# A change to a kernel

A Trainium2 kernel in raw Bass. Each change is traced through the code before it is run; then its result is given, and at the end why.

## The inputs

The reference program's inputs, by name, type and shape:

~~~text
L0_attn_x: float32 [2, 2048, 256]
L0_attn_qkv_w: float32 [256, 768]
L0_attn_qkv_b: float32 [768]
L0_attn_out_w: float32 [256, 256]
L0_attn_out_b: float32 [256]
L0_ffn_g1: float32 [256]
L0_ffn_be1: float32 [256]
L0_ffn_mix_w: float32 [256, 256]
L0_ffn_mix_b: float32 [256]
L0_ffn_g2: float32 [256]
L0_ffn_be2: float32 [256]
L0_ffn_router_w: float32 [256, 8]
L0_ffn_w1: float32 [8, 256, 1024]
L0_ffn_b1: float32 [8, 1024]
L0_ffn_w2: float32 [8, 1024, 256]
L0_ffn_b2: float32 [8, 256]
~~~

## The kernel

This version passes the check below. Parts that the changes do not touch are left out, as marked.

~~~python
import concourse.bass as bass
from concourse import mybir
from contextlib import ExitStack
F32 = mybir.dt.float32
BF16 = mybir.dt.bfloat16
I32 = mybir.dt.int32
U32 = mybir.dt.uint32
ALU = mybir.AluOpType
ACT = mybir.ActivationFunctionType
AX = mybir.AxisListType
B, S, D = 2, 2048, 256
H, HD = 16, 16
E, F = 8, 1024
P = 128
BH = B * H
T = B * S
NT = T // P
KT = S // P
QC = S // 512
KC = D // P
GT = 4
GROUPS = NT // GT
PARTS = 3
Q_ORDER = (0, 0, 0, 1, 1, 2)
K_ORDER = (0, 1, 2, 0, 1, 0)
ROWS = HD * len(Q_ORDER)
ROWS_M = ROWS + PARTS
EPS = 1e-5
GAP = 110.0
QUAD = 4
UNITS = H // QUAD
REGION = T + P
ROW = D + 2
TILES = 71
EARLY = 36
EARLY_GROUPS = GROUPS - 2
# ... lines 37 to 40 left out
    def sb(self, name, shape, dtype):
        return self.stack.enter_context(self.nc.sbuf_tensor(name, shape, dtype))
    def ps(self, name, shape, dtype=F32):
        return self.stack.enter_context(self.nc.psum_tensor(name, shape, dtype))
    def sem(self, name):
        return self.stack.enter_context(self.nc.semaphore(name))
class Chain:
    def __init__(self, engine, sem, base=0):
        self.engine, self.sem, self.base, self.n = engine, sem, base, 0
# ... lines 50 to 53 left out
def project(nc, dram, keep, hi_all):
    with ExitStack() as stack:
        m = Mem(nc, stack)
        lines = E * F // P
        slot_words = 2 * S
        room = keep["w1_place"]
        raw = m.sb("qkv_raw", [P, KC + 1, H * 3 * HD], F32)
        trig = m.sb("trig", [P, 2, H, HD // 2], F32)
        trig_q = m.sb("trig_q", [P, 2, H, HD // 2], F32)
        rot_a = m.sb("rot_a", [P, KC + 1, H, HD // 2], F32)
        rot_b = m.sb("rot_b", [P, KC + 1, H, HD // 2], F32)
        w_qk = m.sb("w_qk", [P, KC + 1, 4, P], F32)
        w_v = m.sb("w_v", [P, KC + 1, D], F32)
        bias_qk = m.sb("bias_qk", [P, 4], F32)
        b_in = m.sb("b_in", [P, P], F32)
        XT = 4
# ... lines 70 to 77 stand in the diff
        select = m.sb("select", [P, KC, 4, 32], BF16)
        key_sum = m.sb("key_sum", [P, KC, GROUPS], F32)
        mean = m.sb("bd_mean", [P, B, KC], F32)
        key_mean = m.sb("bd_key_mean", [P, B, KC, 32], BF16)
        longest_in = m.sb("bd_longest_in", [P, GROUPS], F32)
        longest = m.sb("bd_longest", [P, B], F32)
        q_norm = m.sb("bd_q_norm", [P, B, 512], F32)
        bound = m.sb("bd_bound", [P, B, 512], F32)
        spread = m.sb("bd_spread", [P, B, 512], F32)
        negmid = m.sb("bd_negmid", [P, B, 512], BF16)
        zeros = m.sb("bd_zeros", [BH, (PARTS - 1) * S], BF16)
# ... lines 89 to 92 left out
        warm = m.sb("warm", [P, 2], F32)
# ... lines 94 to 103 left out
        filled = m.sem("pj_filled")
# ... lines 105 to 119 left out
        mid_ready = m.sem("pj_mid_ready")
        lo_ready = m.sem("pj_lo_ready")
        q_squared = m.sem("pj_q_squared")
        k_squared = m.sem("pj_k_squared")
        v_ready = m.sem("pj_v_ready")
        normed = m.sem("bd_normed")
        norms_read = m.sem("bd_norms_read")
        step = m.sem("bd_step")
        longest_ready = m.sem("bd_longest_ready")
        mean_ready = m.sem("bd_mean_ready")
        averaged = m.sem("bd_averaged")
        bound_ready = m.sem("bd_bound_ready")
        negmid_ready = m.sem("bd_negmid_ready")
        mean_read = m.sem("bd_mean_read")
        narrow_ready = m.sem("bd_narrow_ready")
        counted = m.sem("bd_counted")
        stored = [m.sem(f"pj_stored{i}") for i in range(4)]
        stored_mid = m.sem("bd_stored_mid")
        x_rows = dram["x"].rearrange("b s c -> (b s) c")
        identity, v_all = keep["identity"], keep["v_all"]
        V_EARLY = QC
        def tokens(g):
            return slice(g * 512, (g + 1) * 512)
        with nc.Block() as block:
            @block.sync
            def _(sp):
                def load_x(g):
                    if g >= 2:
                        sp.wait_ge(x_turned, KC * (g - 1))
                    sp.dma_start(x_in[:, g % 2, :, :], x_rows[tokens(g), :].rearrange("(a p) n -> p a n", p=P)
                                 ).then_inc(loaded_x[g % 2], 16)
                def store_parts(g):
                    b, c = g // QC, g % QC
                    for ft in range(4):
                        sp.wait_ge(lo_ready, 4 * g + ft + 1)
                        rows = slice(b * D + (ft % 2) * P, b * D + (ft % 2) * P + P)
                        cols = slice(c * 512, (c + 1) * 512)
# ... lines 157 to 163 stand in the diff
                        sp.dma_start(dram["negmax"][b * H:(b + 1) * H, 0, c * 512:(c + 1) * 512],
                                     negmid[32 * c:32 * c + H, b, :]).then_inc(stored_mid, 16)
                sp.dma_start(trig[:, :, :, :].rearrange("p t h j -> p (t h j)"),
                             dram["trig"].partition_broadcast(P)).then_inc(loaded_trig, 16)
                sp.dma_start(raw[:, 0:KC, :], dram["qkv_w"].rearrange("(s p) n -> p s n", p=P)).then_inc(loaded_w, 16)
                load_x(0)
                sp.dma_start(raw[:, KC, :], dram["qkv_b"].partition_broadcast(P)).then_inc(loaded_b, 16)
                load_x(1)
                sp.wait_ge(zeroed, 2)
                sp.dma_start(b_in[0:lines, :], dram["b1"].rearrange("e (c p) -> (e c) p", p=P)).then_inc(loaded_b1, 16)
                sp.wait_ge(zeros_ready, 1)
                sp.dma_start(dram["negmax"][:, 1:, :].rearrange("h t n -> h (t n)"), zeros[:, :]
                             ).then_inc(stored_mid, 16)
# ... lines 177 to 190 stand in the diff
                    sp.wait_ge(stored[ft], 32 * GROUPS)
                sp.wait_ge(stored_mid, 16 * (1 + B * QC))
            @block.gpsimd
            def _(pool):
                g_ = nc.gpsimd
                for tile in (keep["identity"], keep["identity16"]):
                    g_.memset(tile[:, :], 0.0).then_inc(filled, 1)
                pool.wait_ge(filled, 2)
                for tile in (keep["identity"], keep["identity16"]):
                    g_.affine_select(out=tile[:, :], in_=tile[:, :], compare_op=ALU.not_equal, fill=1.0,
                                     base=0, pattern=[[-1, P]], channel_multiplier=1).then_inc(identity_ready, 1)
                g_.memset(zeros[:, :].bitcast(U32), 0).then_inc(zeros_ready, 1)
                g_.memset(select[:, :, :, :], 1.0).then_inc(filled, 1)
                for kc in range(KC):
                    pool.wait_ge(filled, 2 * kc + 3)
                    g_.affine_select(out=select[:, kc, :, :], in_=select[:, kc, :, :], compare_op=ALU.is_ge,
                                     fill=0.0, base=P * kc, pattern=[[0, 4], [-HD, 32]], channel_multiplier=1
                                     ).then_inc(filled, 1)
                    pool.wait_ge(filled, 2 * kc + 4)
# ... lines 210 to 218 stand in the diff
                        if g >= 2:
                            pool.wait_ge(normed, g - 1)
                        hi = hi_all[:, ft, tokens(g)]
# ... lines 222 to 228 stand in the diff
                    square(1)
                    for ft in range(1, 4):
                        take_lowest(ft)
            @block.scalar
# ... lines 233 to 238 stand in the diff
                def take_hi(g, ft):
                    act.wait_ge(qk_done, 4 * g + ft + 1)
                    total = key_sum[:, ft - 2, g:g + 1] if ft >= 2 else None
                    nc.scalar.activation(hi_all[:, ft, tokens(g)], p_qk[ft][:, :], ACT.Identity,
# ... lines 243 to 251 stand in the diff
                        act.wait_ge(normed, g - 1)
                    nc.scalar.activation(squares[:, g % 2, ft, :], hi_all[:, ft, tokens(g)], ACT.Square
                                         ).then_inc(k_squared, 1)
                def root(b):
                    act.wait_ge(longest_ready, b + 1)
                    nc.scalar.activation(bound[:, b, :], q_norm[:, b, :], ACT.Sqrt, scale=longest[:, b:b + 1]
                                         ).then_inc(bound_ready, 1)
                for g in range(2):
                    for kc in range(KC):
                        copy_xT(g, kc)
                act.wait_ge(bias_ready, 1)
                for g in range(GROUPS):
                    if g == QC + 2:
# ... lines 265 to 275 left out
                    if g + 2 < GROUPS:
# ... lines 277 to 279 left out
            def _(dve):
                v = nc.vector
                steps = Chain(dve, rot_step)
                v.memset(warm[:, :], 1.0).then_inc(zeroed, 1)
# ... lines 284 to 292 left out
                for n, table in enumerate((trig_q, trig)):
                    cos = table[:, 0, :, :].unsqueeze(1).broadcast_to([P, KC + 1, H, HD // 2])
                    sin = table[:, 1, :, :].unsqueeze(1).broadcast_to([P, KC + 1, H, HD // 2])
# ... lines 296 to 300 left out
                    steps.then(v.tensor_tensor(out[:, :, :, 0:8], rot_a[:, :, :, :], rot_b[:, :, :, :], ALU.subtract))
# ... lines 302 to 313 left out
                def take_rest(g, ft):
# ... lines 315 to 317 left out
                    v.scalar_tensor_tensor(rest[:, ft, :], p_qk[ft][:, :], bias_qk[:, ft:ft + 1],
                                           hi_all[:, ft, tokens(g)], ALU.add, ALU.subtract).then_inc(rest_ready, 1)
                def add_v(g, i):
                    b, c = g // QC, g % QC
                    dve.wait_ge(v_done, 2 * g + i + 1)
                    dst = v_all[:, b * H:(b + 1) * H, 4 * c + 2 * i:4 * c + 2 * i + 2, :]
                    v.tensor_tensor(dst.rearrange("p h a w -> p a h w"),
                                    p_v[i][:, :, :].rearrange("p a (h w) -> p a h w", w=HD),
                                    w_v[:, KC, :].rearrange("p (h w) -> p h w", w=HD).unsqueeze(1)
                                    .broadcast_to([P, 2, H, HD]), ALU.add).then_inc(v_ready, 1)
                def read_norms(g):
                    b, c = g // QC, g % QC
# ... lines 330 to 333 left out
                def find_longest(b):
                    dve.wait_ge(norms_read, 2 * QC * (b + 1))
                    v.tensor_reduce(longest[:, b:b + 1], longest_in[:, b * QC:(b + 1) * QC], AX.X, ALU.max
                                    ).then_inc(longest_ready, 1)
                    bounding.then(v.tensor_reduce(mean[:, b, :], key_sum[:, :, b * QC:(b + 1) * QC], AX.X, ALU.add))
                    bounding.then(v.tensor_scalar(mean[:, b, :], mean[:, b, :], -0.5 / S, None, ALU.mult))
# ... lines 340 to 354 left out
                for g in range(GROUPS):
# ... lines 356 to 359 left out
                    if g == QC + 1:
# ... lines 361 to 363 left out
                    if g == QC + 2:
                        set_middle(0)
                    if g + 2 < GROUPS:
# ... lines 367 to 373 left out
                read_norms(GROUPS - 1)
# ... lines 375 to 390 left out
            def _(pe):
# ... lines 392 to 423 left out
                def take_norms(g):
                    turns = min(g + 3, GROUPS)
# ... lines 426 to 430 left out
                    pe.wait_ge(k_squared, 2 * g + 2)
                    for out, first in ((p_x[0], 2), (p_x[1], 0)):
                        for kc in range(KC):
                            last = nc.tensor.matmul(out[:, :], select[:, kc, :, :].rearrange("p r h -> p (r h)"),
                                                    squares[:, g % 2, first + kc, :],
                                                    start=(kc == 0), stop=(kc == KC - 1))
                    last.then_inc(normed, 1)
                def average(b):
# ... lines 439 to 441 left out
                    else:
                        pe.wait_ge(rest_ready, 4 * GROUPS)
                    for kc in range(KC):
                        for c in range(QC):
                            last = nc.tensor.matmul(p_mean[b][32 * c:32 * c + 32, :], key_mean[:, b, kc, :],
                                                    hi_all[:, kc, tokens(b * QC + c)],
# ... lines 448 to 458 left out
                pe.wait_ge(filled, 7)
                for g in range(GROUPS):
# ... lines 461 to 468 left out
                    if g + 2 < GROUPS:
                        turn_x(g + 2)
                    if g == QC + 1:
# ... lines 472 to 476 left out
                take_norms(GROUPS - 1)
# ... lines 478 to 485 left out
def quad(q):
    slot = (q + 1) % UNITS
    return slice(slot * QUAD, (slot + 1) * QUAD)
def load_head(engine, dram, bh, q_rows, k_rows, loaded):
    for n, (part_q, part_k) in enumerate(zip(Q_ORDER, K_ORDER)):
        rows = slice(n * HD, (n + 1) * HD)
        engine.dma_start(q_rows[rows, :], dram["qk"][0][part_q, bass.ds(bh * HD, HD), :]).then_inc(loaded, 16)
        engine.dma_start(k_rows[rows, :], dram["qk"][1][part_k, bass.ds(bh * HD, HD), :]).then_inc(loaded, 16)
def maxima(nc, dram, keep):
    with ExitStack() as stack:
        m = Mem(nc, stack)
        q_rows = m.sb("mx_q", [P, S], BF16)
        k_rows = m.sb("mx_k", [P, S], BF16)
        negmax = m.sb("mx_negmax", [P, KT], F32)
# ... lines 500 to 502 left out
        parts = columns[:, 0:PARTS * KT].rearrange("p (t a) -> p t a", t=PARTS)
        turned = m.sb("mx_turned", [PARTS * KT, P], BF16)
        p_s = [m.ps(f"mx_s{i}", [P, S]) for i in range(2)]
# ... lines 506 to 512 left out
        stored = m.sem("mx_stored")
        p_turn = p_s[0][:, 0:P // 2].bitcast(BF16)
        with nc.Block() as block:
            @block.sync
            def _(sp):
                wide = sp.value_load(keep["wide"][0:1, 0:1], min_val=0, max_val=P)
                with sp.If(wide > 0):
                    sp.sem_inc(stored, 16)
                    sp.sem_inc(parts_turned, 1)
                    with sp.Fori(0, BH) as bh:
                        sp.wait_ge(parts_turned, bh + 1)
                        load_head(sp, dram, bh, q_rows, k_rows, loaded)
                        sp.wait_ge(row_ready, bh + 1)
# ... lines 526 to 531 stand in the diff
                with pe.If(wide > 0):
                    with pe.Fori(0, BH) as bh:
                        pe.wait_ge(loaded, (bh + 1) * (16 * 12))
                        for qt in range(KT):
                            if qt >= 2:
                                pe.wait_ge(reduced, bh * KT + qt - 1)
                            for c in range(QC):
                                last = nc.tensor.matmul(p_s[qt % 2][:, c * 512:(c + 1) * 512],
                                                        q_rows[0:ROWS, qt * P:(qt + 1) * P],
                                                        k_rows[0:ROWS, c * 512:(c + 1) * 512], start=True, stop=True)
# ... lines 542 to 547 left out
            def _(dve):
                wide = dve.value_load(keep["wide"][0:1, 0:1], min_val=0, max_val=P)
                with dve.If(wide > 0):
                    nc.vector.memset(columns[:, :], 0.0)
                    with dve.Fori(0, BH) as bh:
                        steps = Chain(dve, split, bh * 4)
                        for qt in range(KT):
                            dve.wait_ge(scored, bh * KT + qt + 1)
                            nc.vector.tensor_reduce(negmax[:, qt:qt + 1], p_s[qt % 2][:, :], AX.X, ALU.max, negate=True
# ... lines 557 to 559 left out
                        steps.then(nc.vector.tensor_copy(parts[:, 0, :], negmax[:, :]))
                        steps.then(nc.vector.tensor_tensor(rest1[:, :], negmax[:, :], parts[:, 0, :], ALU.subtract))
                        steps.then(nc.vector.tensor_copy(parts[:, 1, :], rest1[:, :]))
                        steps.then(nc.vector.tensor_tensor(rest2[:, :], rest1[:, :], parts[:, 1, :], ALU.subtract))
                        nc.vector.tensor_copy(parts[:, 2, :], rest2[:, :]).then_inc(parts_ready, 1)
                        dve.wait_ge(parts_turned, bh + 2)
                        dve.wait_ge(stored, bh * 16 + 16)
                        nc.vector.tensor_copy(turned[:, :], p_turn[0:PARTS * KT, :]).then_inc(row_ready, 1)
# ... lines 568 to 590 left out
def norm_factors(dve, steps, w):
# ... lines 592 to 594 left out
    steps.then(dve.tensor_tensor(w["apart"], stats[:, :, 1], stats[:, :, 4], ALU.subtract))
# ... lines 596 to 599 left out
def layer_norm(dve, steps, out, inp, w):
    norm_scale(dve, steps, inp, w)
    for a in range(GT):
        last = dve.tensor_scalar(out[:, a, :], inp[:, a, :], w["rstd"][:, a:a + 1], w["shift"][:, a:a + 1],
                                 ALU.mult, ALU.add)
    steps.then(last)
def norm_scratch(m, name, tiles=GT):
    w = {"stats": m.sb(name + "_stats", [P, tiles, 6], F32),
         "bits": m.sb(name + "_bits", [P, tiles], I32)}
# ... lines 609 to 619 stand in the diff
    NG = KT * QUAD // PAIR
    RING = 6
    NB = UNITS * NG
    NR = UNITS * KT
    LEAD = 2 * KT
    FIRST = (2, 0, 1)
    JOBS = 10
    OUT_AT = {14: (0, 0), 16: (0, 2), 18: (1, 0), 20: (1, 2)}
    NORM_AT = {48: 0, 52: 1}
    MIX_AT = {56: (0, 0), 58: (0, 2), 60: (1, 0), 62: (1, 2)}
    SENT_AT = {80: 0, 84: 1}
    ROUTER_AT = {88: 0, 90: 4}
    COUNT_AT = 118
    assert NB % RING == 2 and NB % BUFFERS == 2
    with ExitStack() as stack:
        m = Mem(nc, stack)
        k_rows = keep["k_rows"]
# ... lines 637 to 644 stand in the diff
        heads_T = m.sb("at_heads_T", [P, KC, 512], F32)
        p_s = [m.ps(f"at_s{i}", [P, PAIR * 512]) for i in range(BUFFERS)]
        p_o = m.ps("at_po", [P, 512])
        small = m.ps("at_small", [P, 512])
        out_w = m.sb("rt_out_w", [P, KC, D], F32)
        mix_w = m.sb("rt_mix_w", [P, KC, D], F32)
        router_w = m.sb("rt_router_w", [P, KC, E], F32)
        rows = {n: m.sb("rt_" + n, [P, D], F32) for n in ("out_b", "g1", "be1", "mix_b", "g2", "be2")}
        x_in = m.sb("rt_x_in", [P, GT, D], F32)
# ... lines 654 to 669 left out
        place = m.sb("rt_place", [P, GT, E], F32)
# ... lines 671 to 675 left out
        lower = m.sb("rt_lower", [P, P], BF16)
# ... lines 677 to 690 left out
        room = keep["place"]
        at_quad, at_v, at_probs = 2 * S, 2 * S * UNITS, 2 * S * UNITS + probs_at
        w1_at = [at_v + BH * KT * HD // 2, at_v + BH * KT * HD // 2 + KC * F, 0]
        w1_now = [room[:, a:a + KC * F].rearrange("p (s n) -> p s n", s=KC) for a in w1_at]
        hT = room[:, KC * F:2 * KC * F].rearrange("p (u s n) -> p u s n", u=2, s=FC)
        w2 = room[:, at_quad:at_quad + E * FC * D].rearrange("p (e s n) -> p e s n", e=E, s=FC)
        b2 = room[:, at_probs:at_probs + E * D].rearrange("p (e n) -> p e n", e=E)
        xT_at = at_probs + E * D
        xT = room[:, xT_at:xT_at + 2 * KC * P].rearrange("p (u s n) -> p u s n", u=2, s=KC)
        y_at = xT_at + 2 * KC * P
        y = room[:, y_at:y_at + 2 * D].rearrange("p (u n) -> p u n", u=2)
        biased = room[:, y_at + 2 * D:y_at + 3 * D]
        rows_now = v_one[0][:, :, :, :].rearrange("p h a w -> p (h a w)")[:, 0:XR * ROW].rearrange("p (r n) -> p r n", r=XR)
# ... lines 704 to 710 stand in the diff
        scored = m.sem("at_scored")
        exp_done = m.sem("at_exp_done")
        weighed = m.sem("at_weighed")
        o_copied = m.sem("at_o_copied")
        den_ready = m.sem("at_den_ready")
        o_normed = m.sem("at_o_normed")
        repacked = [m.sem(f"at_repacked{u}") for u in range(2)]
        small_done = m.sem("at_small_done")
        small_read = m.sem("at_small_read")
# ... lines 720 to 743 left out
        final = room[:, at_quad:at_quad + NT * D].rearrange("p (a n) -> p a n", a=NT)
# ... lines 745 to 749 left out
        stored = m.sem("cb_stored")
# ... lines 751 to 771 left out
        LAST = GROUPS - 1
# ... lines 773 to 789 left out
            if g < 4:
                return {2: (0,), 3: (1,)}.get(g, ())
            return (g // PAIR,) if g % PAIR else ()
        def spread(name):
            return rows[name][:, :].unsqueeze(1).broadcast_to([P, GT, D])
        def first_job(i):
            return (i - 1) * JOBS
        with nc.Block() as block:
# ... lines 798 to 813 stand in the diff
                    i, q = unit // UNITS, unit % UNITS
                    sp.wait_ge(o_normed, unit + 1)
                    if i:
                        sp.wait_ge(small_done, (i - 1) * JOBS + 2)
                    for h in range(QUAD):
                        row = (q % 2) * QUAD * HD + h * HD
                        sp.dma_start(heads_T[row:row + HD, q // 2, :], o_sb[q % 2][2 * HD * h:2 * HD * h + HD, :]
                                     ).then_inc(repacked[q % 2], 16)
                def load_x(i):
                    sp.wait_ge(x_biased, i + 1)
                    sp.dma_start(x_in[:, :, :], x_rows[bass.ds(i * 512, 512), :].rearrange("(a p) n -> p a n", p=P)
                                 ).then_inc(loaded_x, 16)
                def keep_sum(i):
                    sp.wait_ge(kept, i + 2)
# ... lines 828 to 834 stand in the diff
                                 ).then_inc(loaded_k[q], 16)
                    if q == 1:
                        load_q(0, 0, 1, 1)
                for dst, src in ((out_w, "out_w"), (mix_w, "mix_w"), (router_w, "router_w")):
                    sp.dma_start(dst[:, :, :], dram[src].rearrange("(s p) n -> p s n", p=P)).then_inc(loaded_w, 16)
                for name in rows:
                    sp.dma_start(rows[name][:, :], dram[name].partition_broadcast(P)).then_inc(loaded_w, 16)
                for q in range(2, UNITS):
                    load_q(0, 0, q, q)
                    repack(q - 2)
                load_x(0)
                for c in range(1, QC):
                    for q in range(UNITS):
                        load_q(0, c, q, c * UNITS + q)
# ... lines 849 to 851 left out
                for q in range(UNITS):
                    sp.wait_ge(scored, 2 * NG + (QC - 1) * NB + (q + 1) * NG)
                    load_k(sp, dram, keep, 1, q)
                    load_q(1, 0, q, QC * UNITS + q)
                    repack(QC * UNITS + q - 2)
                load_x(QC)
                keep_sum(QC - 1)
# ... lines 859 to 861 left out
                def load_rows(i, r):
                    row = sp.value_load(keep["tile_row"][0:1, bass.ds(i, 1)], min_val=0, max_val=E * REGION - P)
                    if not (isinstance(i, int) and i < XR):
                        sp.wait_ge(added, i * 16 - XR * 16 + 16)
                    sp.dma_start(rows_now[:, r, :], dram["rows_in"][bass.ds(row, P), :]).then_inc(loaded_rows[r], 16)
                def load_w1(i, u):
                    e = sp.value_load(keep["tile_expert"][0:1, bass.ds(i, 1)], min_val=0, max_val=E - 1)
                    src = dram["w1"][bass.ds(e, 1), :, :].rearrange("o (s p) n -> p (o s) n", p=P)
                    if not (isinstance(i, int) and i < W1_RING):
                        sp.wait_ge(hidden, i * 2 - W1_RING * 2 + 2)
                    sp.dma_start(w1_now[u][:, :, :], src).then_inc(loaded_w1[u], 16)
                sp.wait_ge(v_copied, QC * UNITS)
                load_w2(E - 2)
                load_w2(E - 1)
                for c in range(1, QC - 1):
                    for q in range(UNITS):
                        load_q(1, c, q, (c + QC) * UNITS + q)
                        repack((c + QC) * UNITS + q - 2)
                    load_x(c + QC)
                    keep_sum(c + QC - 1)
                for q in range(UNITS):
                    load_q(1, QC - 1, q, LAST * UNITS + q)
# ... lines 884 to 892 left out
                sp.wait_ge(v_copied, GROUPS * UNITS)
# ... lines 894 to 898 left out
                repack(GROUPS * UNITS - 2)
# ... lines 900 to 905 left out
                sp.wait_ge(weighed, GROUPS * NR + LEAD)
                sp.dma_start(b2[:, :, :], dram["b2"].partition_broadcast(P)).then_inc(loaded_b2, 16)
                repack(GROUPS * UNITS - 1)
# ... lines 909 to 917 left out
                def pad(e):
                    end = sp.value_load(keep["ends"][0:1, e:e + 1], min_val=0, max_val=E * REGION - P)
                    sp.dma_start(dram["rows_in"][bass.ds(end, P), 0:D], zero_rows[:, :]).then_inc(padded, 16)
                    sp.dma_start(dram["rows_in"][bass.ds(end, P), D:ROW], pad_home[:, e, :].bitcast(F32)
# ... lines 922 to 930 left out
                sp.wait_ge(sent, GROUPS + 1)
# ... lines 932 to 938 left out
                def store(g):
                    sp.dma_start(out_rows[:, piece(g), :], final[:, piece(g), :]).then_inc(stored, 16)
# ... lines 941 to 946 left out
                sp.wait_ge(stored, 16 * PIECES)
            @block.gpsimd
            def _(pool):
                def copy_v(unit, heads):
                    pool.wait_ge(weighed, unit * KT + KT)
                    nc.gpsimd.tensor_copy(v_one[heads[1] % 2][:, :, :, 0:HD],
                                          v_all[:, bass.ds(heads[0] * H + heads[1] * QUAD, QUAD), :, :]
# ... lines 954 to 959 left out
                def route(i, q):
# ... lines 961 to 973 left out
                    if q == 3:
                        pool.wait_ge(placed, i + 1)
                        nc.gpsimd.tensor_tensor(spare[:, :], lmax[:, 0:1], lmax[:, 1:2], ALU.add)
                        for n in range(2):
                            for a in range(GT):
                                nc.gpsimd.indirect_dma_start(
                                    out=dram["rows_in"], in_=sent_rows[:, n, a, :], in_offset=None,
                                    out_offset=bass.IndirectOffsetOnAxis(ap=pos[:, n, a:a + 1], axis=0)
# ... lines 982 to 987 left out
                g.affine_select(out=lower[:, :], in_=ones[:, :], compare_op=ALU.is_gt, fill=0.0, base=0,
# ... lines 989 to 1005 left out
                copy_v(UNITS, (1 // QC, 0))
# ... lines 1007 to 1012 left out
                for i in range(1, GROUPS):
                    for q in range(UNITS):
                        if i < LAST or q + 1 < UNITS:
                            copy_v(i * UNITS + q + 1, ((i + (q + 1) // UNITS) // QC, (q + 1) % UNITS))
# ... lines 1017 to 1019 left out
                def finish(i, r):
                    u = r % 2
                    e = pool.value_load(keep["tile_expert"][0:1, bass.ds(i, 1)], min_val=0, max_val=E - 1)
                    pool.wait_ge(x_turned, i + 1)
                    nc.gpsimd.tensor_tensor(biased[:, :], b2[:, bass.ds(e, 1), :].rearrange("p o n -> p (o n)"),
                                            rows_now[:, r, D + 1:D + 2].broadcast_to([P, D]), ALU.mult
# ... lines 1026 to 1033 left out
                    nc.gpsimd.indirect_dma_start(
                        out=dram["rows_out"], in_=y[:, u, :], in_offset=None,
                        out_offset=bass.IndirectOffsetOnAxis(ap=rows_now[:, r, D:D + 1].bitcast(U32), axis=0),
                        compute_op=ALU.add
                    ).then_inc(added, 16)
                def send_last(k):
# ... lines 1040 to 1042 left out
                    for at in range(2 * k, 2 * k + 2):
                        n, a = at // GT, at % GT
                        nc.gpsimd.indirect_dma_start(
                            out=dram["rows_in"], in_=sent_rows[:, n, a, :], in_offset=None,
                            out_offset=bass.IndirectOffsetOnAxis(ap=pos[:, n, a:a + 1], axis=0)
                        ).then_inc(scattered, 16)
                pool.wait_ge(loaded_b2, 16)
                for turn in range(TAIL_TURNS + 1):
                    for r in range(XR):
# ... lines 1052 to 1055 left out
                        if i == SEND_AFTER + GT:
                            pool.wait_ge(scattered, GROUPS * (16 * 2 * GT))
# ... lines 1058 to 1062 left out
                pool.wait_ge(kept_stored, 16 * (GROUPS + 1))
# ... lines 1064 to 1070 left out
            def _(act):
# ... lines 1072 to 1082 left out
                def silu(i, r):
                    u = r % 2
                    e = act.value_load(keep["tile_expert"][0:1, bass.ds(i, 1)], min_val=0, max_val=E - 1)
                    act.wait_ge(y_done, i + 1)
                    for fc in range(FC):
                        if fc % (FC // 2) == 0:
                            act.wait_ge(hidden, i * 2 + 1 + fc // (FC // 2))
                        last = nc.scalar.activation(hT[:, u, fc, :], p_h[u][:, fc, :], ACT.Silu,
                                                    bias=keep["b1"][:, bass.ds(e, 1), fc])
                        if fc % (FC // 2) == FC // 2 - 1:
                            last.then_inc(h_ready, 1)
                def copy_xT(i, r):
                    act.wait_ge(x_turned, i + 1)
                    nc.scalar.activation(xT[:, r % 2, :, :], p_x[:, :, :], ACT.Identity).then_inc(xT_ready, 1)
                def scale_y(i, r):
# ... lines 1098 to 1101 left out
                    nc.scalar.activation(y[:, u, :], p_y[u][:, :], ACT.Identity, scale=rows_now[:, r, D + 1:D + 2]
# ... lines 1103 to 1111 left out
                for i in range(1, GROUPS):
# ... lines 1113 to 1135 left out
                for a in range(BY_ACT * GT):
                    last = nc.scalar.activation(final[:, a, :], final[:, a, :], ACT.Identity,
# ... lines 1138 to 1141 left out
            def _(pe):
                def score(i, n):
                    q, g = n // NG, n % NG
                    if g == 0 or n == 2:
                        pe.wait_ge(loaded_k[q], (i // QC) * (16 * 6) + 16 * (6 if q == 0 else 7))
                        pe.wait_ge(loaded_q[q % 2], i * (2 * 16 * 7) + (q // 2 + 1) * (16 * 7))
                    for s in range(PAIR):
                        kt, h = (g * PAIR + s) // QUAD, (g * PAIR + s) % QUAD
                        for j in range(0, P, 32):
                            last = nc.tensor.matmul(p_s[n % BUFFERS][j:j + 32, s * 512:(s + 1) * 512],
                                                    k_rows[0:ROWS_M, quad(q).start + h, kt * P + j:kt * P + j + 32],
                                                    q_rows[q % 2][0:ROWS_M, h, :], start=True, stop=True)
                    last.then_inc(scored, 1)
                def weigh(i, q, kt):
# ... lines 1156 to 1158 left out
                    for h in range(QUAD):
                        g, s = (kt * QUAD + h) // PAIR, (kt * QUAD + h) % PAIR
# ... lines 1161 to 1164 left out
                def turn(src, kc, job):
                    pe.wait_ge(small_read, job + 1)
                    for a in range(GT):
                        last = nc.tensor.transpose(small[:, a * P:(a + 1) * P], src[:, a, kc * P:(kc + 1) * P],
# ... lines 1169 to 1175 left out
                def product(weights, moved, tiles, width, job, pieces):
                    for piece in pieces:
# ... lines 1178 to 1183 left out
                    done = pieces[-1] == len(tiles) * KC - 1
# ... lines 1185 to 1187 left out
                def count(i, job):
                    pe.wait_ge(both_ready, i + 1)
                    pe.wait_ge(small_read, job + 1)
                    quarters(small[:, 0:GT * E], lower, both[:, :, :], True, True)
                    quarters(small[:, GT * E:2 * GT * E], ones, both[:, :, :], True, True, lone=True
                             ).then_inc(small_done, 1)
                def route(i, at, job):
                    if at in OUT_AT:
                        half, first = OUT_AT[at]
                        if first == 0:
                            for u in range(2):
                                pe.wait_ge(repacked[u], (i + 1) * UNITS * (8 * QUAD))
                        return product(out_w, heads_T, (2 * half, 2 * half + 1), D, job, (first, first + 1))
# ... lines 1201 to 1203 left out
                    elif at in MIX_AT:
                        half, first = MIX_AT[at]
                        return product(mix_w, turned, (2 * half, 2 * half + 1), D, job, (first, first + 1))
# ... lines 1207 to 1209 left out
                    elif at in ROUTER_AT:
                        first = ROUTER_AT[at]
                        return product(router_w, turned, range(GT), E, job, range(first, first + 4))
# ... lines 1213 to 1237 left out
                for i in range(1, GROUPS - 1):
# ... lines 1239 to 1257 left out
                def reduce(r, i):
                    u = r % 2
                    e = pe.value_load(keep["tile_expert"][0:1, bass.ds(i, 1)], min_val=0, max_val=E - 1)
                    pe.wait_ge(y_scaled, i + 1)
                    for fc in range(FC):
                        if fc % (FC // 2) == 0:
                            pe.wait_ge(h_ready, i * 2 + 5 + fc // (FC // 2))
                        last = nc.tensor.matmul(p_y[u][:, :], hT[:, u, fc, :],
                                                w2[:, bass.ds(e, 1), fc, :].rearrange("p o n -> p (o n)"),
# ... lines 1267 to 1286 left out
                pe.wait_ge(o_copied, GROUPS * UNITS + 1)
# ... lines 1288 to 1306 left out
            def _(dve):
                v = nc.vector
                class Job:
                    def __init__(self, first):
                        self.first, self.n = first, 0
                    def arrived(self):
                        dve.wait_ge(small_done, self.first + self.n + 1)
                        self.n += 1
                def copy_out(i, q):
                    unit = i * UNITS + q
                    dve.wait_ge(weighed, unit * KT + KT + LEAD)
                    if unit >= 2:
                        dve.wait_ge(repacked[q % 2], unit // 2 * (16 * QUAD))
# ... lines 1320 to 1328 left out
                def route(i, steps, job, beside):
# ... lines 1330 to 1341 left out
                    dve.wait_ge(small_read, job.first + job.n + 1)
# ... lines 1343 to 1360 left out
                    dve.wait_ge(small_read, job.first + job.n + 1)
# ... lines 1362 to 1379 left out
                    steps.then(v.tensor_tensor(logit[:, :, :], logits,
                                               lmax[:, :].unsqueeze(2).broadcast_to([P, GT, E]), ALU.subtract))
# ... lines 1382 to 1388 left out
                    steps.then(v.tensor_tensor(prob[:, :, :], prob[:, :, :],
                                               prob_sum[:, :].unsqueeze(2).broadcast_to([P, GT, E]), ALU.mult))
# ... lines 1391 to 1399 left out
                    for n in range(2):
                        last = v.tensor_tensor(chosen[:, n, :, :],
                                               iota_e[:, :].unsqueeze(1).broadcast_to([P, GT, E]),
                                               top_f[:, n, :].unsqueeze(2).broadcast_to([P, GT, E]),
# ... lines 1404 to 1412 left out
                    for a in range(GT):
                        v.tensor_tensor(place[:, a, :], counts[:, 0, a, :], carry[:, :], ALU.add)
                        steps.then(v.tensor_tensor(carry[:, :], carry[:, :], counts[:, 1, a, :], ALU.add))
                    dve.sem_inc(small_read, 1)
                    for n in range(2):
                        last = v.tensor_tensor(picked[:, n, :, :], chosen[:, n, :, :], place[:, :, :], ALU.mult)
# ... lines 1419 to 1443 left out
                job = Job(first_job(GROUPS))
# ... lines 1445 to 1475 left out
def find_experts(v, steps, cum, scratch, out):
    passed, row, iota_t = scratch["passed"], scratch["row"], scratch["iota_t"]
    steps.then(v.tensor_tensor(passed[:, :, :], cum[:, :].unsqueeze(1).broadcast_to([P, EARLY, E]),
                               iota_t[:, :].unsqueeze(2).broadcast_to([P, EARLY, E]), ALU.is_le))
    steps.then(v.tensor_reduce(row[:, :], passed[:, :, :], AX.X, ALU.add))
    steps.then(v.tensor_scalar(out, row[:, 0:out.shape[1]], float(E - 1), None, ALU.min))
def add_jumps(v, steps, jump, scratch):
    passed, row, iota_t = scratch["passed"], scratch["row"], scratch["iota_t"]
    steps.then(v.tensor_tensor(passed[:, :, :], passed[:, :, :],
                               jump[:, :].unsqueeze(1).broadcast_to([P, EARLY, E]), ALU.mult))
    steps.then(v.tensor_reduce(row[:, :], passed[:, :, :], AX.X, ALU.add))
    steps.then(v.scalar_tensor_tensor(row[:, :], iota_t[:, :], float(P), row[:, :], ALU.mult, ALU.add))
def plan_early(nc, dve, steps, carry, keep, scratch, planned):
# ... lines 1489 to 1493 left out
    steps.then(v.tensor_tensor(used[:, :], tiles[:, :], cum[:, :], ALU.subtract))
# ... lines 1495 to 1499 left out
def plan_rest(nc, dve, steps, carry, keep, scratch, ended, planned):
    v = nc.vector
    count, tiles, used, row = (scratch[n] for n in ("count", "tiles", "used", "row"))
    rest = TILES - EARLY
    v.tensor_copy(keep["ends"][:, :], carry[:, :]).then_inc(ended, 1)
    count_tiles(v, steps, carry, scratch, P - 1)
    steps.then(v.tensor_tensor(tiles[:, :], tiles[:, :], used[:, :], ALU.subtract))
    cum = running_sum(v, steps, scratch)
    find_experts(v, steps, cum, scratch, keep["tile_expert"][:, EARLY:TILES])
    steps.then(v.tensor_tensor(count[:, 0:E - 1], used[:, 1:E], used[:, 0:E - 1], ALU.subtract))
    steps.then(v.tensor_tensor(count[:, 0:E - 1], count[:, 0:E - 1], tiles[:, 0:E - 1], ALU.subtract))
# ... lines 1511 to 1513 left out
    steps.then(v.scalar_tensor_tensor(row[:, :], used[:, 0:1].broadcast_to([P, EARLY]), float(P), row[:, :],
                                      ALU.mult, ALU.add))
    v.tensor_scalar(keep["tile_row"][:, EARLY:TILES], row[:, 0:rest], carry[:, E - 1:E], None, ALU.min
                    ).then_inc(planned, 1)
def program(nc, dram):
    with ExitStack() as stack:
        m = Mem(nc, stack)
        keep = {
            "identity": m.sb("identity", [P, P], F32),
            "identity16": m.sb("identity16", [P, P], BF16),
            "ends": m.sb("ends", [P, E], I32),
            "tile_expert": m.sb("tile_expert", [P, TILES], I32),
            "tile_row": m.sb("tile_row", [P, TILES], I32),
# ... lines 1527 to 1538 stand in the diff
        maxima(nc, dram, keep)
        attend_route_experts(nc, dram, keep)
_NAMES = {'x': 'L0_attn_x', 'qkv_w': 'L0_attn_qkv_w', 'qkv_b': 'L0_attn_qkv_b', 'out_w': 'L0_attn_out_w',
          'out_b': 'L0_attn_out_b', 'g1': 'L0_ffn_g1', 'be1': 'L0_ffn_be1', 'mix_w': 'L0_ffn_mix_w',
          'mix_b': 'L0_ffn_mix_b', 'g2': 'L0_ffn_g2', 'be2': 'L0_ffn_be2', 'router_w': 'L0_ffn_router_w',
          'w1': 'L0_ffn_w1', 'b1': 'L0_ffn_b1', 'w2': 'L0_ffn_w2', 'b2': 'L0_ffn_b2'}
def _trig_table():
    import numpy as np
    inv_freq = (1.0 / 10000.0 ** (np.arange(0, HD, 2, dtype=np.float32) / np.float32(HD))).astype(np.float32)
    angle = np.arange(H, dtype=np.float32)[:, None] * inv_freq[None, :]
    return np.stack([np.cos(angle), np.sin(angle)]).astype(np.float32).reshape(-1)
def kernel(**inputs):
# ... lines 1551 to 1555 left out
    arrays, dram = {}, {}
# ... lines 1557 to 1559 left out
    for name, a in arrays.items():
        dram[name[3:]] = nc.dram_tensor(name, a.shape, _mybir.dt.from_np(a.dtype), kind="ExternalInput").ap()
    dram["out"] = nc.dram_tensor("out_0", (B, S, D), F32, kind="ExternalOutput").ap()
    dram["qk"] = [nc.dram_tensor(f"{n}_parts", (PARTS, BH * HD, S), BF16, kind="Internal").ap() for n in "qk"]
    dram["negmax"] = nc.dram_tensor("negmax", (BH, PARTS, S), BF16, kind="Internal").ap()
    dram["rows_in"] = nc.dram_tensor("rows_in", (E * REGION, ROW), F32, kind="Internal").ap()
    dram["rows_out"] = nc.dram_tensor("rows_out", (2 * T + E * P, D), F32, kind="Internal").ap()
    dram["kept"] = nc.dram_tensor("kept", (T, D), F32, kind="Internal").ap()
# ... lines 1568 to 1570 left out
~~~

## The check

Each version is built for the chip and then run in the instruction-level simulator with its race detector on. The run must end, and the outputs must be finite and agree with the reference within bounds. A version can fail by a data race, a semaphore race, a deadlock, NaN or inf, wrong values, a read of memory that it has not written, or a refusal by the build. The simulator fills memory that was never written with NaN and refuses most reads of bytes that still belong to an earlier tile.

## Change 1, to the kernel above

~~~diff
--- before.py
+++ after.py
@@ -70,8 +70,9 @@
         xT = room[:, 0:XT * KC * 512].rearrange("p (u k n) -> p u k n", u=XT, k=KC)
         x_in = room[:, 2 * slot_words:2 * slot_words + 2 * GT * D].rearrange("p (u a n) -> p u a n", u=2, a=GT)
         lower_at = 2 * slot_words + 2 * GT * D
-        lower = room[:, lower_at:lower_at + 4 * (PARTS - 1) * 256].bitcast(BF16).rearrange(
-            "p (k t n) -> p k t n", k=4, t=PARTS - 1)
+        lower_words = 4 * (PARTS - 1) * 256
+        lower = [place.bitcast(BF16).rearrange("p (k t n) -> p k t n", k=4, t=PARTS - 1) for place in (
+            room[:, lower_at:lower_at + lower_words], m.sb("qk_lower_odd", [P, lower_words], F32)[:, :])]
         rest = room[:, 3 * slot_words:3 * slot_words + 4 * 512].rearrange("p (k n) -> p k n", k=4)
         squares_at = 3 * slot_words + 4 * 512
         squares = room[:, squares_at:squares_at + 2 * 4 * 256].bitcast(BF16).rearrange("p (u k n) -> p u k n", u=2, k=4)
@@ -157,7 +158,7 @@
                         sp.dma_start(dram["qk"][ft // 2][0, rows, cols], hi_all[:, ft, tokens(g)]
                                      ).then_inc(stored[ft], 16)
                         sp.dma_start(dram["qk"][ft // 2][1:, rows, cols].rearrange("t r n -> r t n"),
-                                     lower[:, ft, :, :]).then_inc(stored[ft], 16)
+                                     lower[g % 2][:, ft, :, :]).then_inc(stored[ft], 16)
                 def store_negmid(b):
                     sp.wait_ge(negmid_ready, b + 1)
                     for c in range(QC):
@@ -177,14 +178,21 @@
                 for g in range(GROUPS):
                     if g + 2 < GROUPS:
                         load_x(g + 2)
-                    if g == QC + 1:
-                        for ft in range(4):
-                            sp.wait_ge(stored[ft], 32 * QC)
-                        load_k(sp, dram, keep, 0, 0)
                     if g:
                         store_parts(g - 1)
+                    if g == QC + 1:
+                        for ft in range(2, 4):
+                            sp.wait_ge(stored[ft], 32 * QC)
+                    if g > QC:
+                        first = 2 * (g - QC - 1)
+                        load_k(sp, dram, keep, 0, 0, range(first, first + 2))
                     if g == GROUPS - 1:
                         store_negmid(0)
+                        for ft in range(2):
+                            sp.wait_ge(stored[ft], 32)
+                        sp.wait_ge(k_squared, 2 * QC)
+                        sp.wait_ge(stored_mid, 16 * (1 + QC))
+                        load_q_rows(sp, dram, keep, 0, 0, 0)
                 store_parts(GROUPS - 1)
                 store_negmid(1)
                 for ft in range(4):
@@ -210,9 +218,6 @@
                     g_.affine_select(out=select[:, kc, :, :], in_=select[:, kc, :, :], compare_op=ALU.is_ge,
                                      fill=0.0, base=HD - 1 - P * kc, pattern=[[0, 4], [HD, 32]],
                                      channel_multiplier=-1).then_inc(filled, 1)
-                pool.wait_ge(filled, 7)
-                g_.memset(keep["k_rows"][ROWS:ROWS_M, quad(0), :], 1.0).then_inc(filled, 1)
-                pool.wait_ge(filled, 8)
                 for g in range(GROUPS):
                     def square(ft):
                         pool.wait_ge(hi_ready, 4 * g + ft + 1)
@@ -222,7 +227,7 @@
                         g_.tensor_tensor(squares[:, g % 2, ft, :], hi, hi, ALU.mult).then_inc(q_squared, 1)
                     def take_lowest(ft):
                         pool.wait_ge(mid_ready, 4 * g + ft + 1)
-                        g_.tensor_tensor(lower[:, ft, 1, :], rest[:, ft, :], lower[:, ft, 0, :], ALU.subtract
+                        g_.tensor_tensor(lower[g % 2][:, ft, 1, :], rest[:, ft, :], lower[g % 2][:, ft, 0, :], ALU.subtract
                                          ).then_inc(lo_ready, 1)
                     square(0)
                     take_lowest(0)
@@ -233,6 +238,8 @@
             def _(act):
                 act.wait_ge(zeroed, 2)
                 nc.scalar.activation(warm[:, 1:2], warm[:, 0:1], ACT.Sqrt).then_inc(warmed, 1)
+                nc.scalar.activation(keep["k_rows"][ROWS:ROWS_M, quad(0), :],
+                                     warm[ROWS:ROWS_M, 0:1].unsqueeze(1).broadcast_to([PARTS, QUAD, S]), ACT.Identity)
                 def copy_xT(g, kc):
                     act.wait_ge(x_turned, KC * g + kc + 1)
                     nc.scalar.activation(xT[:, g % XT, kc, :], p_x[kc][:, :], ACT.Identity).then_inc(xT_ready[kc], 1)
@@ -243,9 +250,9 @@
                                          bias=bias_qk[:, ft:ft + 1], accum_out=total).then_inc(hi_ready, 1)
                 def take_mid(g, ft):
                     act.wait_ge(rest_ready, 4 * g + ft + 1)
-                    if g:
-                        act.wait_ge(stored[ft], 32 * g)
-                    nc.scalar.activation(lower[:, ft, 0, :], rest[:, ft, :], ACT.Identity).then_inc(mid_ready, 1)
+                    if g >= 2:
+                        act.wait_ge(stored[ft], 32 * (g - 1))
+                    nc.scalar.activation(lower[g % 2][:, ft, 0, :], rest[:, ft, :], ACT.Identity).then_inc(mid_ready, 1)
                 def square(g, ft):
                     act.wait_ge(hi_ready, 4 * g + ft + 1)
                     if g >= 2:
@@ -526,6 +533,9 @@
                         sp.dma_start(dram["negmax"][bass.ds(bh, 1), :, :].rearrange("o t (a n) -> (o t a) n", n=P),
                                      turned[:, :]).then_inc(stored, 16)
                     sp.wait_ge(stored, 16 * (BH + 1))
+                    sp.dma_start(keep["q_rows"][0][ROWS:ROWS_M, :, :],
+                                 dram["negmax"][0:QUAD, :, 0:512].rearrange("h t n -> t h n")).then_inc(stored, 16)
+                    sp.wait_ge(stored, 16 * (BH + 2))
             @block.tensor
             def _(pe):
                 wide = pe.value_load(keep["wide"][0:1, 0:1], min_val=0, max_val=P)
@@ -609,11 +619,20 @@
     for n in ("var", "apart", "mean2", "rstd", "shift", "half", "t"):
         w[n] = m.sb(f"{name}_{n}", [P, tiles], F32)
     return {n: t[tuple(slice(None) for _ in t.shape)] for n, t in w.items()}
-def load_k(sp, dram, keep, b, q):
-    for n, part in enumerate(K_ORDER):
-        src = dram["qk"][1][part, (b * H + q * QUAD) * HD:(b * H + (q + 1) * QUAD) * HD, :]
+def load_k(sp, dram, keep, b, q, pieces=range(len(K_ORDER))):
+    for n in pieces:
+        src = dram["qk"][1][K_ORDER[n], (b * H + q * QUAD) * HD:(b * H + (q + 1) * QUAD) * HD, :]
         sp.dma_start(keep["k_rows"][n * HD:(n + 1) * HD, quad(q), :],
                      src.rearrange("(h w) n -> w h n", w=HD)).then_inc(keep["loaded_k"][q], 16)
+def load_q_rows(sp, dram, keep, b, c, q):
+    u, cols = q % 2, bass.ds(c * 512, 512)
+    for n, part in enumerate(Q_ORDER):
+        src = dram["qk"][0][part, (b * H + q * QUAD) * HD:(b * H + (q + 1) * QUAD) * HD, cols]
+        sp.dma_start(keep["q_rows"][u][n * HD:(n + 1) * HD, :, :],
+                     src.rearrange("(h w) n -> w h n", w=HD)).then_inc(keep["loaded_q"][u], 16)
+    sp.dma_start(keep["q_rows"][u][ROWS:ROWS_M, :, :],
+                 dram["negmax"][b * H + q * QUAD:b * H + (q + 1) * QUAD, :, cols]
+                 .rearrange("h t n -> t h n")).then_inc(keep["loaded_q"][u], 16)
 def attend_route_experts(nc, dram, keep):
     PAIR = 2
     BUFFERS = 3
@@ -637,8 +656,7 @@
         probs_at = BH * KT * HD
         q_at = probs_at + RING * PAIR * 512
         probs = keep["w2_place"][:, probs_at:q_at].rearrange("p (r n) -> p r n", r=RING)
-        q_rows = [keep["w2_place"][:, q_at + u * 1024:q_at + (u + 1) * 1024].bitcast(BF16)
-                  .rearrange("p (h n) -> p h n", h=QUAD) for u in range(2)]
+        q_rows = keep["q_rows"]
         v_one = [m.sb(f"at_v{u}", [P, QUAD, KT, 2 * HD], F32) for u in range(2)]
         o_sb = [m.sb(f"at_o{u}", [P, 512], F32) for u in range(2)]
         den = m.sb("at_den", [P, 512], F32)
@@ -704,7 +722,7 @@
         p_h = [p_s[u][:, 0:FC * P].rearrange("p (s n) -> p s n", s=FC) for u in range(2)]
         p_y = [p_s[2][:, u * 512:u * 512 + D] for u in range(2)]
         p_x = p_o[:, 0:KC * P].rearrange("p (s n) -> p s n", s=KC)
-        loaded_q = [m.sem(f"at_loaded_q{u}") for u in range(2)]
+        loaded_q = keep["loaded_q"]
         loaded_k = keep["loaded_k"]
         v_ones = m.sem("at_v_ones")
         v_copied = m.sem("at_v_copied")
@@ -798,16 +816,8 @@
             @block.sync
             def _(sp):
                 def load_q(b, c, q, unit):
-                    u = q % 2
                     sp.wait_ge(scored, unit * NG + NG)
-                    cols = bass.ds(c * 512, 512)
-                    for n, part in enumerate(Q_ORDER):
-                        src = dram["qk"][0][part, (b * H + q * QUAD) * HD:(b * H + (q + 1) * QUAD) * HD, cols]
-                        sp.dma_start(q_rows[u][n * HD:(n + 1) * HD, :, :],
-                                     src.rearrange("(h w) n -> w h n", w=HD)).then_inc(loaded_q[u], 16)
-                    sp.dma_start(q_rows[u][ROWS:ROWS_M, :, :],
-                                 dram["negmax"][b * H + q * QUAD:b * H + (q + 1) * QUAD, :, cols]
-                                 .rearrange("h t n -> t h n")).then_inc(loaded_q[u], 16)
+                    load_q_rows(sp, dram, keep, b, c, q)
                 def repack(unit):
                     if isinstance(unit, int) and unit < 0:
                         return
@@ -828,7 +838,6 @@
                     sp.dma_start(dram["rows_out"][bass.ds(i * 512, 512), :].rearrange("(a p) n -> p a n", p=P),
                                  total[:, :, :]).then_inc(kept_stored, 16)
                 sp.sem_inc(scored, 2 * NG)
-                load_q(0, 0, 0, 0)
                 for q in range(1, UNITS):
                     load_k(sp, dram, keep, 0, q)
                     sp.dma_start(k_rows[ROWS:ROWS_M, quad(q), :], k_rows[ROWS:ROWS_M, quad(0), :]
@@ -1527,12 +1536,15 @@
             "wide": m.sb("wide", [P, 1], I32),
             "wide_ready": m.sem("wide_ready"),
             "loaded_k": [m.sem(f"loaded_k{q}") for q in range(UNITS)],
+            "loaded_q": [m.sem(f"loaded_q{u}") for u in range(2)],
             "b1": m.sb("b1_turned", [P, E, F // P], F32),
             "place": m.sb("place", [P, 4 * S * UNITS], F32),
         }
         keep["w1_place"] = keep["place"][:, 0:2 * S * UNITS]
         keep["w2_place"] = keep["place"][:, 2 * S * UNITS:]
         keep["v_all"] = keep["w2_place"][:, 0:BH * KT * HD].rearrange("p (h a w) -> p h a w", h=BH, a=KT)
+        keep["q_rows"] = [keep["place"][:, 4 * S * UNITS - (2 - u) * QUAD * 256:][:, 0:QUAD * 256].bitcast(BF16)
+                          .rearrange("p (h n) -> p h n", h=QUAD) for u in range(2)]
         keep["k_rows"] = keep["w1_place"].bitcast(BF16).rearrange("p (h n) -> p h n", h=H)
         hi_all = keep["w2_place"][:, BH * KT * HD:].bitcast(BF16).rearrange("p (k n) -> p k n", k=4)
         project(nc, dram, keep, hi_all)
~~~

### Trace

1. Hunks in order.
- `lower` becomes a list of two: the old place in `room` and a new SBUF tensor `qk_lower_odd` of 2048 words.
- `store_parts` stores `lower[g % 2]`.
- The sync loop: `store_parts(g - 1)` now precedes the `stored` waits. `load_k` is split in pairs over g = 5, 6, 7. `load_q_rows` is issued at g = 7.
- Pool: the memset of `k_rows[96:99]` and its two waits go. `take_lowest` uses `lower[g % 2]`.
- Act: an `Identity` from `warm` writes `k_rows[96:99]`. `take_mid` waits `stored[ft]` at `32 * (g - 1)` from g = 2.
- `maxima`: one added DMA of negmax rows into `q_rows[0]`, on `stored`.
- `load_k` gets `pieces`; `load_q_rows` is hoisted; `q_rows` and `loaded_q` move to `keep`; `load_q(0, 0, 0, 0)` goes.

2. Places. `place` is 32768 words. `w2_place` starts at 16384, `v_all` takes its words 0 to 8191, and `hi_all` 8192 to 16383, 2048 words per `ft`. `q_rows[0]` starts at 32768 - 2048 = 30720, which is `w2_place` word 14336. The old `q_at` was 8192 + 6*2*512 = 14336, so the place is the same. It is also `hi_all[:, 3, 0:2048]`, batch 0. The shape is 1024 words, 2048 BF16, 4 x 512: right.

3. Space. The growth is 2048 * 4 = 8 KiB. `place` is 128 KiB, and the printed `project` tensors come to roughly 48 KiB before the growth. About 185 KiB with the rest of `keep` lies well below the roughly 208 KiB the Trainium skill (SBUF) gives.

4. The ones rows. Pool counts on `filled` are 2 + 1 + 4 = 7, and the printed PE wait is `pe.wait_ge(filled, 7)`, so nothing printed needs the eighth. Act reads `warm[96:99, 0:1]` after `act.wait_ge(zeroed, 2)`. The neighbouring warm-up activation writes only column 1. The input starts at partition 96 and the output at 96 too; three partitions fit. `load_k` writes rows 0 to 95, so the two do not overlap. `quad(0)` is slot 1, words 4096 to 8191; `xT` ends at 4096 and `x_in` begins at 8192. Closed.

5. `load_k` pieces. At g = 5 `first` is 0, at 6 it is 2, at 7 it is 4: six pieces once each, 96 on `loaded_k[0]`, which is what `score` waits for. `range` holds exactly those numbers. The count is right.

6. Does the early `load_q_rows` overwrite live `hi_all[:, 3, 0:2048]`? Readers are the batch 0 stores, the Act squares and `take_rest`. Squares: `k_squared` gains 2 per group, and the wait is `2 * QC` = 8. `take_rest(3, 3)` precedes `mid_ready` and `lo_ready`, for which `store_parts(3)` waited. `average` reads `hi_all` `kc` 0 and 1 only. The stores rest on `stored[3]`, taken up in step 8. `stored_mid` at 16 * 5 has exactly zeros plus four negmid stores issued, so that count is exact.

7. Now `lower[g % 2]` reuse. Each group issues two DMAs per `ft`, each `.then_inc(stored[ft], 16)`. The old wait before `take_mid(g, ft)` was `32 * g`, with exactly 32*g issued: group g's stores need `lo_ready` of g, which comes after. The new wait is `32 * (g - 1)`. Trip g = 2: the wait is 32. Group 0 gives 32 and should be the one meant. May group 1 already be in flight? `store_parts(1)` waits only `sp.wait_ge(lo_ready, 4 * g + ft + 1)`, that is 5 + ft. `take_mid(1)` has no `stored` wait at all, and `lower[1]` is separate memory. Nothing printed holds group 1's stores for group 0's completion. So 64 counts are issued and 32 are waited for.
Middle trip g = 4: the wait is 96, with up to 128 issued. Last trip g = 7: the wait is 192, with up to 224 issued.
Does one queue order them? The Trainium skill (DMA: Bandwidth & Descriptors) says completion is not FIFO per issuing engine, and that when two DMAs in flight share one semaphore the later one's early engine completions can fill the count; it asks for one semaphore per in-flight slot. Here `stored[ft]` is indexed by `ft`, not by `g % 2`. At g = 2, 16 from group 0's first store plus 16 from a store of group 1 meets 32 while the DMA still reads `lower[0][:, ft]`, which Act then overwrites. Followed to a failure: the wait can be met by different increments.

8. The sync waits. At g = 5 the old order put `sp.wait_ge(stored[ft], 32 * QC)` before `store_parts(4)`: 128 issued, 128 waited. Now `store_parts(4)` comes first, so 160 are issued against 128. `load_k` reads K parts in DRAM that group 3 may not have finished writing. Does `lo_ready` of group 4 give more? It implies `take_mid(4)` passed its wait at 96, no more. At g = 7 the wait of 32 on `stored[0]` and `stored[1]` stands against 7 * 32 = 224 issued, the same fault. Whether another ordering exists in left-out lines cannot matter for g = 5, since both lines stand in the one sync stream.

9. `maxima`. In the wide branch `stored` is 16 + 16*32 = 16 * (BH + 1), then the added DMA brings 16 * (BH + 2): exact. The `loaded_q[0]` load of `project` has no printed wait on `loaded_q[0]` before this block; whether its write of rows 96 to 98 is over before the added one is left as a doubt. The branch depends on `wide`, which the printed lines do not fix.

10. `attend_route_experts`. The removed `load_q(0, 0, 0, 0)` is replaced by seven DMAs on the same `loaded_q[0]`, 112 counts, which `score` expects for q = 0. Its wait on `scored` at NG was already met by `sp.sem_inc(scored, 2 * NG)`. Closed; no wait is starved and no cycle appears.

11. Weighing. Space, shapes and counts hold. The earliest fault is `take_mid` at g = 2: two in-flight stores share `stored[ft]` and the threshold is below what is issued. The same kind of fault follows at g = 5 on the sync engine. The kernel elsewhere keeps a semaphore per slot (`loaded_x[g % 2]`, `repacked[u]`, `loaded_rows[r]`), which gives the exactness this change loses. A race detector would be expected to report a wait that different increments can meet before any wrong value shows; the resulting overwrite of `lower` is the lesser alternative.

Verdict before the run: it fails with a semaphore race (chance of passing: 12 in 100).

### Result

The version failed with a semaphore race.

~~~text
SemaphoreRace: Activation (I-396) waits for semaphore $147 pj_stored0 >= 32, which can be met by SP (I-66) (incremented it to 16), SP (I-67) (incremented it to 32) and also by SP (I-80) (incremented it to 48), SP (I-81) (incremented it to 64): on hardware the wait may pass after either.
~~~

## Trying a fix

Step 7 found it: at g = 2 `take_mid` waits for 32 on `pj_stored0`; I-66 and I-67 are group 0's stores, I-80 and I-81 group 1's. Each parity of `lower` needs its own semaphores. Step 8's waits need them too; step 9's DMA gets a `loaded_q` wait.

~~~diff
--- before.py
+++ after.py
@@ -135,5 +135,5 @@
         narrow_ready = m.sem("bd_narrow_ready")
         counted = m.sem("bd_counted")
-        stored = [m.sem(f"pj_stored{i}") for i in range(4)]
+        stored = [[m.sem(f"pj_stored{u}_{i}") for i in range(4)] for u in range(2)]
         stored_mid = m.sem("bd_stored_mid")
         x_rows = dram["x"].rearrange("b s c -> (b s) c")
@@ -157,7 +157,7 @@
                         cols = slice(c * 512, (c + 1) * 512)
                         sp.dma_start(dram["qk"][ft // 2][0, rows, cols], hi_all[:, ft, tokens(g)]
-                                     ).then_inc(stored[ft], 16)
+                                     ).then_inc(stored[g % 2][ft], 16)
                         sp.dma_start(dram["qk"][ft // 2][1:, rows, cols].rearrange("t r n -> r t n"),
-                                     lower[g % 2][:, ft, :, :]).then_inc(stored[ft], 16)
+                                     lower[g % 2][:, ft, :, :]).then_inc(stored[g % 2][ft], 16)
                 def store_negmid(b):
                     sp.wait_ge(negmid_ready, b + 1)
@@ -183,5 +183,6 @@
                     if g == QC + 1:
                         for ft in range(2, 4):
-                            sp.wait_ge(stored[ft], 32 * QC)
+                            for u in range(2):
+                                sp.wait_ge(stored[u][ft], 16 * QC)
                     if g > QC:
                         first = 2 * (g - QC - 1)
@@ -190,5 +191,5 @@
                         store_negmid(0)
                         for ft in range(2):
-                            sp.wait_ge(stored[ft], 32)
+                            sp.wait_ge(stored[0][ft], 32)
                         sp.wait_ge(k_squared, 2 * QC)
                         sp.wait_ge(stored_mid, 16 * (1 + QC))
@@ -197,5 +198,6 @@
                 store_negmid(1)
                 for ft in range(4):
-                    sp.wait_ge(stored[ft], 32 * GROUPS)
+                    for u in range(2):
+                        sp.wait_ge(stored[u][ft], 16 * GROUPS)
                 sp.wait_ge(stored_mid, 16 * (1 + B * QC))
             @block.gpsimd
@@ -252,5 +254,5 @@
                     act.wait_ge(rest_ready, 4 * g + ft + 1)
                     if g >= 2:
-                        act.wait_ge(stored[ft], 32 * (g - 1))
+                        act.wait_ge(stored[g % 2][ft], 32 * (g // 2))
                     nc.scalar.activation(lower[g % 2][:, ft, 0, :], rest[:, ft, :], ACT.Identity).then_inc(mid_ready, 1)
                 def square(g, ft):
@@ -525,4 +527,5 @@
                 wide = sp.value_load(keep["wide"][0:1, 0:1], min_val=0, max_val=P)
                 with sp.If(wide > 0):
+                    sp.wait_ge(keep["loaded_q"][0], 16 * 7)
                     sp.sem_inc(stored, 16)
                     sp.sem_inc(parts_turned, 1)
~~~

Each `take_mid` now waits for every store issued so far on its parity. At g = 5, group 4's stores follow `take_mid(4)`, which already waited for 64, so their increments come after the counted ones; the wait for 32 at g = 7 is covered by the same chain. The `loaded_q` wait meets exactly 112. Risks: four more semaphores, a left-out use of `stored`, and a hidden overlap in the early `load_q_rows`. A pass is likelier than not. Chance of passing: 83 in 100.

The patched version passed the check.

The run bears out the parity semaphores; the patched version was not run on a chip. The patch cures the race and keeps both `lower` slots, the split `load_k` and the early `load_q_rows`. The added `loaded_q` wait runs only when `wide > 0`; no run tested that hunk alone, and whether the branch was taken is not shown.

## Why change 1 failed

A wait for at least a count is exact when any increment that it did not count is ordered after the wait, or after the increments that it counted. Group 1's increments were ordered after neither. Before the change the wait was `32 * g` with exactly that much issued, since group g's stores need its own `lo_ready`.

A chip could be harmed: the Trainium skill (DMA: Bandwidth & Descriptors) gives no FIFO completion per issuing engine. On one ring a later store's increment comes after an earlier store's read, but nothing is ordered across engines. Engines that run ahead can supply the 32 counts from both groups while a slower one still reads `lower[0]` for group 0, and Act then overwrites it.

The trace in hindsight. Step 7 decided it, and its counts hold: 64 issued against 32 waited for at g = 2, 128 against 96 at g = 4, 224 against 192 at g = 7. Its example of 16 counts from group 0's first store and 16 from one store of group 1 is too even. Both sides of these stores have 128 rows outermost, so each store runs on the same 16 rings, and all 16 counts of a later store come after group 0's reads; the harm needs uneven counts from the engines.

Step 8 named the same fault on the sync engine, 160 against 128, which the message does not reach; the patched version removes it with the parity waits. Step 8 is wrong that an ordering outside the sync stream cannot matter at g = 5: in the patched version `stored[0][ft]` has 96 issued against 64 there, and the wait is safe through the wait of `take_mid(4)` on Act. The pass bears out, for the simulator, that the tensors of step 3 fit and that the ones rows of step 4 do no harm.

The doubt of step 9 about `q_rows[0]` rows 96 to 98 is met by the added wait for 112 on `loaded_q[0]`, which stands before the loop and so also before `negmax` is rewritten. Whether the wide branch was run is not shown.

To carry over. When a buffer that DMAs read becomes a ring and the reuse wait drops by a generation, check whether later DMAs increment the same semaphore and are ordered neither after that wait nor after the increments that it counts. If so, a semaphore per slot is one cure, and other waits on the old total need recounting.
